# A change to a kernel

A Trainium2 kernel in raw Bass. Each change is traced through the code before it is run; then its result is given, and at the end why.

## The inputs

From the reference program:

~~~python
kernel_name = 'mk_adj_ffn_d2_adj_256_98c791'
~~~

The reference program's inputs, by name, type and shape:

~~~text
x: float32 [64, 256, 256]
adj: float32 [64, 256, 256]
nodemask: float32 [64, 256]
L0_gnn_W: float32 [256, 256]
L0_gnn_b: float32 [256]
L0_ffn_sW1: float32 [256, 256]
L0_ffn_sb1: float32 [256]
L0_ffn_sW2: float32 [256, 128]
L0_ffn_sb2: float32 [128]
L0_ffn_sW3: float32 [128, 256]
L0_ffn_sb3: float32 [256]
L0_ffn_eW1: float32 [4, 256, 128]
L0_ffn_eb1: float32 [4, 128]
L0_ffn_eW2: float32 [4, 128, 64]
L0_ffn_eb2: float32 [4, 64]
L0_ffn_eW3: float32 [4, 64, 256]
L0_ffn_eb3: float32 [4, 256]
L0_ffn_gW: float32 [256, 4]
L0_ffn_gb: float32 [4]
L1_gnn_W: float32 [256, 256]
L1_gnn_b: float32 [256]
L1_ffn_router_w: float32 [8, 256]
L1_ffn_w1: float32 [8, 256, 256]
L1_ffn_b1: float32 [8, 256]
L1_ffn_w2: float32 [8, 256, 256]
L1_ffn_b2: float32 [8, 256]
~~~

## The kernel

This version passes the check below. Parts that the changes do not touch are left out, as marked.

~~~python
from contextlib import ExitStack
import numpy as np
import concourse.bass as bass
from concourse import mybir
fp32 = mybir.dt.float32
f32r = mybir.dt.float32r
bf16 = mybir.dt.bfloat16
i32 = mybir.dt.int32
ALU = mybir.AluOpType
ACT = mybir.ActivationFunctionType
AX = mybir.AxisListType
P = 128
GRAPHS, N, D = 64, 256, 256
TOK = GRAPHS * N
T = 4
PT = T * P
PAIRS = GRAPHS // 2
RING = 4
KD = D // P
E0, E1 = 4, 8
EH1, EH2 = 128, 64
LN_EPS, DEG_EPS = 1e-5, 1e-8
KEY_FLOOR = -88.0
ROW = D + 4
CAP = TOK + P
NJ = TOK // P + E1
TILES = 2 * NJ
R = 2 * E1
SKIP = 1 << 16
C_ID, C_TRI, C_SEL, C_MH, C_ML = 0, 128, 256, 512, 513
C_REV8, C_REV4, C_CAP, C_TOK, C_J, C_PAD = 514, 522, 526, 526 + R, 530 + R, 530 + R + NJ
C_ALL = C_PAD + ROW
def constants():
# ... lines 34 to 46 left out
    c[:, C_CAP:C_CAP + R] = np.tile(CAP * np.arange(E1), 2)
# ... lines 48 to 51 left out
JOBS = [
# ... lines 53 to 58 left out
SPLIT = {j for j, _ in JOBS if j[:2] in ("xT", "AT", "T0", "T1", "S1", "S2", "E1") and not j.startswith("xT3")}
BANK, USE, HI_USE, USES, HI_USES = {}, {}, {}, [0] * 8, [0] * 8
# ... lines 61 to 75 left out
LOW_ROW = 32
def build(nc, a, out):
    routed = [nc.dram_tensor(f"routed{r}", (E1 * CAP + E1 * P, ROW), fp32, kind="Internal").ap() for r in range(2)]
    bias_parts = nc.dram_tensor("bias_parts", (2, 2 * E1, D), fp32, kind="Internal").ap()
    ctx = ExitStack()
    with ctx:
        def sem(name):
            return ctx.enter_context(nc.semaphore(name))
        def keep(name, shape, dt=fp32, stack=ctx):
            return stack.enter_context(nc.sbuf_tensor(name, shape, dt))
# ... lines 86 to 99 left out
        tok = keep("tok", [P, T])
# ... lines 101 to 118 left out
        A = ExitStack()
        def ka(name, shape, dt=fp32):
            return keep(name, shape, dt, A)
        xnY = ka("xnY", [P, T, D])
        xThY, xTlY = ka("xThY", [P, KD, PT], f32r), ka("xTlY", [P, KD, PT], f32r)
        ThY, TlY = ka("ThY", [P, T, D], f32r), ka("TlY", [P, T, D], f32r)
        xT3 = ka("xT3", [P, KD, PT])
        xo = ka("xo", [P, T, D])
        pay = [ka(f"pay_{s}", [P, T, ROW]) for s in range(2)]
        x = [ka(f"x_{s}", [P, T, D]) for s in range(RING)]
        adj = [ka(f"adj_{s}", [P, T, N]) for s in range(2)]
        ATh = [ka(f"ATh_{s}", [P, 2, 2, N], f32r) for s in range(RING)]
        ATl = [ka(f"ATl_{s}", [P, 2, 2, N], f32r) for s in range(RING)]
        junk = ka("junk", [P, T, N], bf16)
# ... lines 133 to 144 left out
        mv = {q: ka("mv" + q, [P, T, 2]) for q in "0123"}
        vp = {q: ka("vp" + q, [P, 16]) for q in "0123"}
        rs = {q: ka("rs" + q, [P, 16]) for q in "0123"}
# ... lines 148 to 156 left out
        C = ExitStack()
        tab_i = keep("tab_i", [P, 2 * TILES], i32, C)
        tab_f = keep("tab_f", [P, 2 * TILES], fp32, C)
        def kc(name, shape, dt=fp32):
            return keep(name, shape, dt, C)
        WC = 2 * KD * D
        b1r = kc("b1r", [P, 2 * E1 * D], f32r)
        U, UT, V2 = 8, 2, 2
        UNITS = TILES // UT
        TURNS_C = UNITS // U
        HALF_UNIT = NJ // UT
        wsel = [kc(f"wsel_{u}", [P, UT, 2]) for u in range(U)]
        isel = [kc(f"isel_{u}", [P, UT, 2], i32) for u in range(U)]
        S = ExitStack()
        keep("leaving", [P, 8 * E1 * P], fp32, S)
        mstage = keep("mstage", [P, E1 * WC], fp32, S)
        w1h = keep("w1h", [P, E1 * WC], f32r, S)
        B = ExitStack()
# ... lines 175 to 184 left out
        ysb = [kc(f"ysb_{u}", [P, UT, D]) for u in range(U)]
        scratch.append([kc(n, [P, NJ, E1]) for n in ("ends_before_1", "jumps_1")])
        C.close()
        ps = [ctx.enter_context(nc.psum_tensor(f"bank{b}", [P, 512], fp32)) for b in range(8)]
# ... lines 189 to 196 left out
        deg_ready = sem("deg_ready")
        var_ready = {q: sem("var_ready" + q) for q in "0123"}
        rstd_ready = {q: sem("rstd_ready" + q) for q in "0123"}
        xn_ready = {q: sem("xn_ready" + q) for q in "0123"}
        nb_steps = sem("power_steps")
        scale_ready = sem("scale_ready")
        x1_ready, x3_ready, x3_summed = sem("x1_ready"), sem("x3_ready"), sem("x3_summed")
        shift_ready, exp_ready, diff_ready, exp2_ready, cb_ready = (sem(s) for s in ("shift_ready", "exp_ready", "diff_ready", "exp2_ready", "cb_ready"))
        gh_ready, gl_ready = sem("gh_ready"), sem("gl_ready")
        mask_ready, idx_ready = sem("mask_ready"), sem("idx_ready")
        choice_steps, dz_ready = sem("choice_steps"), sem("dz_ready")
        pow_ready = {q: sem("pow_ready" + q) for q in "0123"}
        st_ready, mv_ready = {q: sem("st_ready" + q) for q in "0123"}, {q: sem("mv_ready" + q) for q in "0123"}
        scattered = [sem(f"scattered{s}") for s in range(2)]
        x3_stored = sem("x3_stored")
        counts_ready, padded, table_ready = sem("counts_ready"), sem("padded"), sem("table_ready")
        m_loaded, mw_hi, mw_ready = sem("m_loaded"), sem("mw_hi"), sem("mw_ready")
        mw_loaded = [sem(f"mw_loaded{h}") for h in range(4)]
        slot_used = sem("slot_used")
        g_loaded = [sem(f"g_loaded{u}") for u in range(U)]
        returned = [sem(f"returned{u}") for u in range(U)]
        rows_full, gT_hi, gT_lo = sem("rows_full"), sem("gT_hi"), sem("gT_lo")
        hid_full, hf_ready = sem("hid_full"), sem("hf_ready")
        hidT_full, hT_hi, hT_lo = sem("hidT_full"), sem("hT_hi"), sem("hT_lo")
        out_full, y_ready, sel_ready = sem("out_full"), sem("y_ready"), sem("sel_ready")
        dve_setup, act_steps, a_done, m_clear, b_steps, mb_steps = (sem(n) for n in ("dve_setup", "act_steps", "a_done", "m_clear", "b_steps", "mb_steps"))
        mask_turned, mask_loaded, held = sem("mask_turned"), sem("mask_loaded"), sem("held")
        block = ctx.enter_context(nc.Block())
        def val(n, per, k):
            turn, a_turn, first = n
            return first * per + k if a_turn == 0 else turn * (a_turn * per) + (first * per + k)
        def ago(n, d):
            return n[0], n[1], n[2] - d
        def slot(n, ring=RING):
            return n[2] % ring
        def rows_of(n, per, count):
            return bass.ds(val(n, per, 0), count)
        def w0(half, name, lo, cols):
            c0, _ = W0[name]
            return (w0h, w0l)[half][:, c0 + lo:c0 + lo + cols]
        def b3(ap, n):
            return ap.unsqueeze(2).to_broadcast([P, T, n])
        def hold(eng):
            eng.sem_inc(held, 1)
        def loaded(engine, table, first, count, most):
            return nc.values_load_multi_w_load_instructions(table[0:1, bass.ds(first, count)], engines=(engine,), min_val=0, max_val=most)[1]
        STEPS = PAIRS + RING - 1
        FIRST = RING
        TURNS = (PAIRS - 1 - FIRST) // RING
        def over_steps(eng, step):
            for k in range(FIRST):
                step((None, 0, k))
            with eng.Fori(0, TURNS) as j:
                for u in range(RING):
                    step((j, RING, FIRST + u))
            for k in range(FIRST + TURNS * RING, STEPS):
                step((None, 0, k))
        def adj_value(n):
            return 16 * (n[2] // 2) + 16 if n[1] == 0 else n[0] * (16 * n[1] // 2) + 16 * (n[2] // 2) + 16
        def x_value(n):
            return 16 * (n[2] // RING) + 16 if n[1] == 0 else n[0] * 16 + 16 * (n[2] // RING) + 16
        def scatter_value(n):
            each = 2 * T * 16
            return each * (n[2] // 2) + each if n[1] == 0 else n[0] * (each * n[1] // 2) + each * (n[2] // 2) + each
        def active(n):
            return n[1] != 0 or 0 <= n[2] < PAIRS
        def starts(n):
            return n[2] + 1 < PAIRS if n[1] == 0 else True
        MIXED = HALF_UNIT // U
        def over_units(eng, unit, second=lambda: None):
            with eng.Fori(0, MIXED) as j:
                for u in range(U):
# ... lines 269 to 279 left out
        def unit_of(t, u, later=0):
            return t * U + (u + later)
        def in_turn(t, u, later):
            return t + (u + later) // U, (u + later) % U
        def comes(t, u, later):
            return u + later < U or not isinstance(t, int) or t < TURNS_C - 1
        @block.sync
        def _(sp):
# ... lines 288 to 306 left out
            def load(n):
                rows = rows_of(n, PT, PT)
                sp.dma_start(x[slot(n)][:, :, :], a["x"][rows, :].rearrange("(t p) f -> p t f", p=P)).then_inc(x_loaded[slot(n)], 16)
            def load_adj(n):
                rows = rows_of(n, PT, PT)
                sp.dma_start(adj[slot(n, 2)][:, :, :], a["adj"][rows, :].rearrange("(t p) f -> p t f", p=P)).then_inc(adj_loaded[slot(n, 2)], 16)
# ... lines 313 to 321 left out
            def load_experts():
                last, quarter = (None, 0, PAIRS - 1), E1 // 4
                sp.wait_ge(bank_free[BANK["M1g1"]], val(last, USES[BANK["M1g1"]], USE["M1g1"] + 1))
                for h in range(4):
                    experts = mstage[:, h * quarter * WC:(h + 1) * quarter * WC].rearrange("p (e w k n) -> p e w k n", e=quarter, w=2, k=KD)
                    for w, name in enumerate(("w1", "w2")):
                        for e in range(quarter):
                            sp.dma_start(experts[:, e, w, :, :], kp(a[name][h * quarter + e])).then_inc(mw_loaded[h], 16)
            def step(k):
# ... lines 331 to 334 left out
                    if k[1] != 0 or k[2] >= 1:
                        sp.wait_ge(bank_full[BANK["ATg1"]], val(ago(k, 1), USES[BANK["ATg1"]], USE["ATg1"]))
                        hold(sp)
                        sp.wait_ge(deg_ready, val(ago(k, 1), 1, 1))
                        hold(sp)
                    load_adj(nxt)
                if active(d):
                    sp.wait_ge(x3_summed, val(d, 1, 1))
                    hold(sp)
                    sp.dma_start(out[rows_of(d, PT, PT), :].rearrange("(t p) f -> p t f", p=P), xo[:, :, :]).then_inc(x3_stored, 16)
                if starts(k):
                    load(nxt)
            over_steps(sp, step)
            sp.wait_ge(counts_ready, 1)
            for r in range(2):
                for row in loaded(mybir.EngineType.SP, cnt_i, r * E1, E1, E1 * CAP):
                    sp.dma_start(routed[r][bass.ds(row, P), :], fillers).then_inc(padded, 16)
            for s in range(2):
                sp.wait_ge(scattered[s], (PAIRS // 2 + 1) * 2 * T * 16)
            sp.wait_ge(x3_stored, (PAIRS + 1) * 16)
            sp.sem_inc(a_done, 1)
            sp.wait_ge(m_clear, 1)
            sp.wait_ge(mb_kept, 2 * 16)
            for i, row in enumerate((0, LOW_ROW)):
                sp.dma_start(b1r[row:row + 1, :].bitcast(fp32), bias_parts[i].rearrange("(a e) n -> a (e n)", a=1)).then_inc(m_loaded, 16)
            sp.wait_ge(padded, 2 * R * 16)
            def load_unit(t, u, r):
                sp.wait_ge(slot_used, t * U + (u + 1))
                hold(sp)
                for i, row in enumerate(loaded(mybir.EngineType.SP, tab_i, t * (U * UT) + u * UT, UT, E1 * CAP + (E1 - 1) * P)):
                    sp.dma_start(g[u][:, i, :], routed[r][bass.ds(row, P), :]).then_inc(g_loaded[u], 16)
            sp.wait_ge(table_ready, 1)
            over_units(sp, load_unit, lambda: sp.wait_ge(table_ready, 2))
            for u in range(U):
                sp.wait_ge(returned[u], (TURNS_C + 1) * UT * 16)
        @block.scalar
        def _(act):
            def freed(job, n, ins):
                ins.then_inc(bank_free[BANK[job]], 1)
            def full(job, n):
                act.wait_ge(bank_full[BANK[job]], val(n, USES[BANK[job]], USE[job]))
            def high(job, n, dst, func=ACT.Copy):
                full(job, n)
                nc.scalar.activation(dst, ps[BANK[job]][:, :], func).then_inc(hi_done[BANK[job]], 1)
            def high_scaled(job, n, dst, gph, d):
                full(job, n)
                for i in range(2):
                    t = 2 * gph + i
                    ins = nc.scalar.activation(dst[:, t, :], ps[BANK[job]][:, i * D:(i + 1) * D], ACT.Copy, scale=d[:, t:t + 1])
                ins.then_inc(hi_done[BANK[job]], 1)
            def expert_out(i, n):
                job = f"EP{i}"
                full(job, n)
                nc.scalar.activation(ef[:, i, :], ps[BANK[job]][:, :], ACT.Relu, bias=eb2[:, i:i + 1]).then_inc(bank_free[BANK[job]], 1)
            def conv_out(job, n, dst, gph, d):
                full(job, n)
                for i in range(2):
                    t = 2 * gph + i
                    ins = nc.scalar.activation(dst[:, t, :], ps[BANK[job]][:, i * D:(i + 1) * D], ACT.Relu, scale=d[:, t:t + 1])
                ins.then_inc(bank_free[BANK[job]], 1)
            def norm(n, q, src, dst):
                act.wait_ge(rstd_ready[q], val(n, 1, 1))
                for t in range(T):
                    ins = nc.scalar.activation(dst[:, t, 0:D], src[:, t, :], ACT.Identity, scale=rs[q][:, t:t + 1], bias=rs[q][:, 12 + t:13 + t])
                ins.then_inc(xn_ready[q], 1)
            def degrees(n):
                act.wait_ge(adj_loaded[slot(n, 2)], adj_value(n))
                for t in range(T):
                    ins = nc.scalar.activation(junk[:, t, :], adj[slot(n, 2)][:, t, :], ACT.Copy, accum_out=deg[:, t:t + 1])
                ins.then_inc(deg_ready, 1)
            def lead_rows(n):
                for i in range(KD):
                    high(f"xT0k{i}", n, xThA[:, i, :])
            def lead_adj(n):
                for q in range(2):
                    high(f"ATg{q}", n, ATh[slot(n)][:, q, :, :].rearrange("p a b -> p (a b)"))
            def router_in(n, i):
                job = f"xT3k{i}"
                full(job, n)
                nc.scalar.activation(xT3[:, i, :], ps[BANK[job]][:, :], ACT.Copy).then_inc(bank_free[BANK[job]], 1)
            def step(k):
                a, b, c, d, nxt = k, ago(k, 1), ago(k, 2), ago(k, 3), ago(k, -1)
                A, B, C_, D_ = active(a), active(b), active(c), active(d)
# ... lines 418 to 499 left out
            for b in range(2):
                act.dma_start(eb2[:, b:b + 1], a["eb2"].rearrange("e (g a) -> (e g) a", a=1)[b * P:(b + 1) * P, :]).then_inc(bias_loaded, 16)
            act.dma_start(gb[:, :], a["gb"].rearrange("(a n) -> a n", a=1).to_broadcast([P, E0])).then_inc(bias_loaded, 16)
            for w, name in enumerate(("b1", "b2")):
                act.dma_start(mb_stage[w * E1:(w + 1) * E1, :], a[name]).then_inc(bias_loaded, 16)
            degrees((None, 0, 0))
            act.wait_ge(w_loaded, 16 * 16)
            for i in range(4):
                cols = slice(i * W0_COLS // 4, (i + 1) * W0_COLS // 4)
                nc.scalar.activation(w0h[:, cols], stage[:, cols], ACT.Copy).then_inc(w_hi, 1)
            act.wait_ge(mb_kept, 2 * 16)
            over_steps(act, step)
            quarter = E1 // 4
            for h in range(4):
                act.wait_ge(mw_loaded[h], 16 * 2 * quarter)
                cols = slice(h * quarter * WC, (h + 1) * quarter * WC)
                nc.scalar.activation(w1h[:, cols], mstage[:, cols], ACT.Copy).then_inc(mw_hi, 1)
            act.sem_inc(y_ready, V2)
            def rows_high(t, u, later):
                n, v = unit_of(t, u, later), (u + later) % V2
                act.wait_ge(rows_full, n + 1)
                nc.scalar.activation(gTh[v][:, :], ps[v][:, :], ACT.Copy).then_inc(gT_hi, 1)
            def gelu(t, u, later):
                n, v = unit_of(t, u, later), (u + later) % V2
                act.wait_ge(hid_full, n + 1)
                nc.scalar.activation(hf[v][:, :], ps[2 + v][:, :], ACT.Gelu).then_inc(hf_ready, 1)
            def hidden_high(t, u):
                n, v = unit_of(t, u), u % V2
                act.wait_ge(hidT_full, n + 1)
                nc.scalar.activation(hTh[v][:, :], ps[4 + v][:, :], ACT.Copy).then_inc(hT_hi, 1)
            def weighted(t, u):
                n, v = unit_of(t, u), u % V2
                act.wait_ge(out_full, n + 1)
                act.wait_ge(sel_ready, n + 1)
                act.wait_ge(returned[u], t * (UT * 16) + UT * 16)
                for i in range(UT):
                    ins = nc.scalar.activation(ysb[u][:, i, :], ps[6 + v][:, i * D:(i + 1) * D], ACT.Copy, scale=wsel[u][:, i, 0:1])
                ins.then_inc(y_ready, 1)
            def unit(t, u, r):
                hidden_high(t, u)
                if comes(t, u, 1):
                    gelu(t, u, 1)
                if comes(t, u, 2):
                    rows_high(t, u, 2)
                weighted(t, u)
            rows_high(0, 0, 0)
            rows_high(0, 0, 1)
            gelu(0, 0, 0)
            over_units(act, unit)
        @block.vector
        def _(dve):
            V = nc.vector
            def low(job, n, dst, hi, op=None):
                dve.wait_ge(hi_done[BANK[job]], val(n, HI_USES[BANK[job]], HI_USE[job]))
                bank = ps[BANK[job]]
                if op is None:
                    ins = V.tensor_tensor(dst, bank[:, :], hi, ALU.subtract)
                else:
                    ins = V.scalar_tensor_tensor(out=dst, in0=bank[:, :], scalar=0.0, in1=hi, op0=op, op1=ALU.subtract)
                ins.then_inc(bank_free[BANK[job]], 1)
            def low_scaled(job, n, dst, hi, gph, d):
                dve.wait_ge(hi_done[BANK[job]], val(n, HI_USES[BANK[job]], HI_USE[job]))
                for i in range(2):
                    t = 2 * gph + i
                    ins = V.scalar_tensor_tensor(out=dst[:, t, :], in0=ps[BANK[job]][:, i * D:(i + 1) * D], scalar=d[:, t:t + 1],
                                                 in1=hi[:, t, :].bitcast(fp32), op0=ALU.mult, op1=ALU.subtract)
                ins.then_inc(bank_free[BANK[job]], 1)
            def stats(n, q, src):
                for t in range(T):
                    ins = V.bn_stats(st[q][:, t, :], src[:, t, :])
                ins.then_inc(st_ready[q], 1)
                dve.wait_ge(st_ready[q], val(n, 1, 1))
                hold(dve)
                for t in range(T):
                    ins = V.bn_aggr(mv[q][:, t, :], st[q][:, t, :])
                ins.then_inc(mv_ready[q], 1)
                dve.wait_ge(mv_ready[q], val(n, 1, 1))
                V.tensor_scalar(vp[q][:, 12:16], mv[q][:, :, 0], -1.0, None, ALU.mult)
                V.tensor_scalar(vp[q][:, 0:T], mv[q][:, :, 1], LN_EPS, None, ALU.add).then_inc(var_ready[q], 1)
            def degree_factors(n):
                dve.wait_ge(deg_ready, val(n, 1, 1))
                V.tensor_scalar(dz[:, :], deg[:, :], 0.0, None, ALU.is_equal).then_inc(dz_ready, 1)
                dve.wait_ge(dz_ready, val(n, 1, 1))
                V.tensor_tensor(vp["0"][:, 4:8], deg[:, :], dz[:, :], ALU.add)
                V.tensor_scalar(nz[:, :], dz[:, :], -1.0, 1.0, ALU.mult, ALU.add)
                V.tensor_scalar(vp["0"][:, 8:12], deg[:, :], 1.0, DEG_EPS, ALU.add, ALU.add).then_inc(var_ready["0"], 1)
            def scales(n):
                dve.wait_ge(rstd_ready["0"], val(n, 1, 1))
                s = slot(n)
                V.tensor_tensor(dsc[s][:, 0, :], rs["0"][:, 4:8], nz[:, :], ALU.mult)
                V.tensor_copy(dsc[s][:, 1, :], rs["0"][:, 8:12])
                V.tensor_tensor(dsc[s][:, 2, :], rs["0"][:, 8:12], mask_cols[:, rows_of(n, T, T)], ALU.mult).then_inc(scale_ready, 1)
            CHOICE_STEPS = 33
            def choices(b, d, B, D_):
                k = [0]
                def after(ins):
                    k[0] += 1
                    ins.then_inc(choice_steps, 1)
                def settle():
                    dve.wait_ge(choice_steps, val(b, CHOICE_STEPS, k[0]))
                r8 = cst[:, C_REV8:C_REV8 + E1].unsqueeze(1).to_broadcast([P, 2 * T, E1])
                b8 = lambda ap: ap.unsqueeze(2).to_broadcast([P, 2 * T, E1])
                F = slice(None)
                if B:
                    job = "GL"
                    dve.wait_ge(bank_full[BANK[job]], val(b, USES[BANK[job]], USE[job]))
                    V.tensor_tensor(ch["lg"][:, 0:T, 0:E0], ps[BANK[job]][:, 0:T * E0].rearrange("p (t e) -> p t e", t=T),
                                    gb[:, :].unsqueeze(1).to_broadcast([P, T, E0]), ALU.add).then_inc(bank_free[BANK[job]], 1)
                    dve.wait_ge(bank_free[BANK[job]], val(b, USES[BANK[job]], USE[job] + 1))
                if D_:
# ... lines 610 to 618 left out
                settle()
                V.tensor_scalar(ch["key"][:, :, :], ch["r1"][:, :, :], KEY_FLOOR, None, ALU.max).then_inc(shift_ready, 1)
                dve.wait_ge(shift_ready, val(b, 1, 1))
                after(V.scalar_tensor_tensor(out=ch["r1"][:, :, :], in0=ch["key"][:, :, :], scalar=0.0, in1=r8, op0=ALU.is_equal, op1=ALU.mult))
# ... lines 623 to 680 left out
                if D_:
                    s = slot(d, 2)
                    after(V.tensor_tensor(rt["q1"][:, :, :], ch["c"][:, T:2 * T, :], ch["oh1"][:, T:2 * T, :], ALU.mult))
                    after(V.tensor_tensor(rt["q2"][:, :, :], ch["c"][:, T:2 * T, :], ch["oh2"][:, T:2 * T, :], ALU.mult))
                    settle()
                    after(V.reduce_sum(pay[s][:, :, D:D + 1], rt["q1"][:, :, :], axis=AX.X))
                    after(V.reduce_sum(pay[s][:, :, D + 1:D + 2], rt["q2"][:, :, :], axis=AX.X))
                    after(V.tensor_copy(pay[s][:, :, D + 2:ROW], tok[:, :].unsqueeze(2).to_broadcast([P, T, 2])))
                    settle()
                    job = "POS"
                    dve.wait_ge(bank_full[BANK[job]], val(d, USES[BANK[job]], USE[job]))
                    after(V.tensor_tensor(rt["pos"][:, :, :], ps[BANK[job]][:, 0:T * R].rearrange("p (t e) -> p t e", t=T),
                                          base[:, :].unsqueeze(1).to_broadcast([P, T, R]), ALU.add))
                    settle()
                    after(V.tensor_tensor(rt["q1"][:, :, :], rt["pos"][:, :, 0:E1], ch["oh1"][:, T:2 * T, :], ALU.mult))
                    after(V.tensor_tensor(rt["q2"][:, :, :], rt["pos"][:, :, E1:R], ch["oh2"][:, T:2 * T, :], ALU.mult))
                    V.tensor_tensor(base[:, :], ps[BANK[job]][:, T * R:(T + 1) * R], base[:, :], ALU.add).then_inc(bank_free[BANK[job]], 1)
                    after(V.tensor_scalar(tok[:, :], tok[:, :], float(PT), None, ALU.add))
                    yield
                    settle()
                    after(V.reduce_sum(idx_f[:, 0, :], rt["q1"][:, :, :], axis=AX.X))
                    after(V.reduce_sum(idx_f[:, 1, :], rt["q2"][:, :, :], axis=AX.X))
                    settle()
                    V.tensor_copy(idx[s][:, :, :], idx_f[:, :, :]).then_inc(idx_ready, 1)
                else:
                    V.sem_inc(choice_steps, 11)
                    k[0] += 11
                assert k[0] == CHOICE_STEPS, k[0]
            def lead_rows(n):
                for i in range(KD):
                    low(f"xT0k{i}", n, xTlA[:, i, :], xThA[:, i, :].bitcast(fp32))
            def lead_adj(n):
                flat = lambda t, q: t[slot(n)][:, q, :, :].rearrange("p a b -> p (a b)")
                for q in range(2):
                    low(f"ATg{q}", n, flat(ATl, q), flat(ATh, q).bitcast(fp32))
            def step(k):
                a, b, c, d, nxt = k, ago(k, 1), ago(k, 2), ago(k, 3), ago(k, -1)
                A, B, C_, D_ = active(a), active(b), active(c), active(d)
# ... lines 719 to 848 left out
            def b_step(ins):
                k[0] += 1
                ins.then_inc(b_steps, 1)
                dve.wait_ge(b_steps, k[0])
# ... lines 853 to 866 left out
            def make_table(r):
                ends_before, jumps = scratch[r]
                b_step(V.tensor_tensor(ends_before[:, :, :], cst[:, C_J:C_J + NJ].unsqueeze(2).to_broadcast([P, NJ, E1]),
                                       rows_to[:, r, :].unsqueeze(1).to_broadcast([P, NJ, E1]), ALU.is_ge))
                b_step(V.tensor_tensor(jumps[:, :, :], ends_before[:, :, :], jump[:, r, :].unsqueeze(1).to_broadcast([P, NJ, E1]), ALU.mult))
                firsts, experts = (tab_f[:, h * TILES + r * NJ:h * TILES + (r + 1) * NJ] for h in range(2))
                b_step(V.reduce_sum(firsts, jumps[:, :, :], axis=AX.X))
                b_step(V.reduce_sum(experts, ends_before[:, :, 0:E1 - 1], axis=AX.X))
                b_step(V.tensor_tensor(firsts, firsts, cst[:, C_J:C_J + NJ], ALU.add))
                for h, part in enumerate((firsts, experts)):
                    ins = V.tensor_copy(tab_i[:, h * TILES + r * NJ:h * TILES + (r + 1) * NJ], part)
                ins.then_inc(table_ready, 1)
# ... lines 879 to 885 left out
            def rows_low(t, u, later):
                n, v = unit_of(t, u, later), (u + later) % V2
                dve.wait_ge(gT_hi, n + 1)
                V.tensor_tensor(gTl[v][:, :], ps[v][:, :], gTh[v][:, :].bitcast(fp32), ALU.subtract).then_inc(gT_lo, 1)
            def hidden_low(t, u):
                n, v = unit_of(t, u), u % V2
                dve.wait_ge(hT_hi, n + 1)
                V.tensor_tensor(hTl[v][:, :], ps[4 + v][:, :], hTh[v][:, :].bitcast(fp32), ALU.subtract).then_inc(hT_lo, 1)
            def select(t, u, r):
                n = unit_of(t, u)
                dve.wait_ge(returned[u], t * (UT * 16) + UT * 16)
                V.tensor_copy(isel[u][:, :, 0:1], g[u][:, :, D + 2:D + 3])
                V.tensor_copy(wsel[u][:, :, 0:1], g[u][:, :, D + r:D + r + 1]).then_inc(sel_ready, 1)
                dve.wait_ge(sel_ready, n + 1)
                V.sem_inc(slot_used, 1)
            def unit(t, u, r):
                hidden_low(t, u)
                select(t, u, r)
                if comes(t, u, 2):
                    rows_low(t, u, 2)
            rows_low(0, 0, 0)
            rows_low(0, 0, 1)
            make_table(1)
            over_units(dve, unit)
        @block.gpsimd
        def _(pool):
            G = nc.gpsimd
            for s in range(2):
                pool.dma_start(idx_credit[:, 2 * s:2 * s + 2], a["consts"][:, 0:2]).then_inc(scattered[s], 2 * T * 16)
            for u in range(U):
                pool.dma_start(idx_credit[:, 4 + 2 * u:6 + 2 * u], a["consts"][:, 0:2]).then_inc(returned[u], UT * 16)
            pool.wait_ge(dve_setup, 3)
            G.sem_inc(x3_stored, 16)
            def power(n, q, cols):
                per = 2 if q == "0" else 1
                pool.wait_ge(var_ready[q], val(n, per, per))
                G.tensor_tensor(rs[q][:, 0:cols], vp[q][:, 0:cols], minus_half[:, 0:cols], ALU.pow).then_inc(pow_ready[q], 1)
                pool.wait_ge(pow_ready[q], val(n, 1, 1))
                G.tensor_tensor(rs[q][:, 12:16], vp[q][:, 12:16], rs[q][:, 0:T], ALU.mult).then_inc(rstd_ready[q], 1)
            def residual(n, name, add, ready):
                for q in range(2):
                    job = f"{name}g{q}"
                    pool.wait_ge(bank_free[BANK[job]], val(n, USES[BANK[job]], USE[job] + 1))
                    half = lambda b: b[:, 2 * q:2 * q + 2, :].rearrange("p a b -> p (a b)")
                    G.tensor_tensor(half(x[slot(n)]), half(x[slot(n)]), half(add), ALU.add).then_inc(ready, 1)
            def send(n):
                pool.wait_ge(idx_ready, val(n, 1, 1))
                hold(pool)
                s = slot(n, 2)
                for t in range(T):
                    for i in range(2):
                        G.indirect_dma_start(out=routed[i], out_offset=bass.IndirectOffsetOnAxis(ap=idx[s][:, i, t:t + 1], axis=0),
                                             in_=pay[s][:, t, :], in_offset=None).then_inc(scattered[s], 16)
            def step(k):
                a, b, c, d, e, nxt = k, ago(k, 1), ago(k, 2), ago(k, 3), ago(k, 4), ago(k, -1)
                A, B, C_, D_ = active(a), active(b), active(c), active(d)
                if k[1] == 0 and k[2] == 0:
                    power(a, "0", 12)
                if C_:
                    power(c, "2", T)
                if D_:
                    pool.wait_ge(xn_ready["3"], val(d, 1, 1))
                    pool.wait_ge(x3_stored, val(d, 16, 16))
                    G.tensor_tensor(xo[:, :, :], x[slot(d)][:, :, :], pay[slot(d, 2)][:, :, 0:D], ALU.add).then_inc(x3_summed, 1)
                if active(e):
                    send(e)
                if A:
                    residual(a, "M0", xnA, x1_ready)
                if starts(k):
                    power(nxt, "0", 12)
# ... lines 956 to 960 left out
            over_steps(pool, step)
            pool.wait_ge(mask_ready, PAIRS)
            G.memset(b1r[:, :].bitcast(fp32), 0.0).then_inc(m_clear, 1)
            send((None, 0, PAIRS - 1))
            def send_back(t, u, r):
                pool.wait_ge(y_ready, unit_of(t, u) + (V2 + 1))
                hold(pool)
                for i in range(UT):
                    G.indirect_dma_start(out=out, out_offset=bass.IndirectOffsetOnAxis(ap=isel[u][:, i, 0:1], axis=0),
                                         in_=ysb[u][:, i, :], in_offset=None, bounds_check=TOK - 1, oob_is_err=False,
                                         compute_op=ALU.add).then_inc(returned[u], 16)
            def all_returned():
                for u in range(U):
                    turns = MIXED + (1 if u < HALF_UNIT - MIXED * U else 0)
                    pool.wait_ge(returned[u], (turns + 1) * UT * 16)
            over_units(pool, send_back, all_returned)
        @block.tensor
        def _(pe):
            mm, turn = nc.tensor.matmul, nc.tensor.transpose
            ident = cst[:, C_ID:C_ID + P]
            def free(job, n):
                pe.wait_ge(bank_free[BANK[job]], val(n, USES[BANK[job]], USE[job]))
            def read_out(job, n):
                pe.wait_ge(bank_free[BANK[job]], val(n, USES[BANK[job]], USE[job] + 1))
            def filled(job, ins):
                ins.then_inc(bank_full[BANK[job]], 1)
            def mm3(o, left, right, start, stop):
                mm(o, left[0], right[0], start=start, stop=False)
                mm(o, left[0], right[1], start=False, stop=False)
                return mm(o, left[1], right[0], start=False, stop=stop)
            def W(name, lo, cols):
                return w0(0, name, lo, cols), w0(1, name, lo, cols)
            def transposes(n, name, src, blocks=range(KD)):
                for k in blocks:
                    job = f"{name}k{k}"
                    free(job, n)
                    for t in range(T):
                        ins = turn(ps[BANK[job]][:, t * P:(t + 1) * P], src[:, t, k * P:(k + 1) * P], ident)
                    filled(job, ins)
            def linear(n, name, xt, h, l, w, bias, graphs=range(2)):
                if 0 in graphs:
                    read_out(f"{xt}k1", n)
# ... lines 1003 to 1027 left out
            def dense(n, job, weights, rights, bias):
                free(job, n)
                o = ps[BANK[job]][:, :]
                if bias is not None:
                    mm(o, brow[:, bias:bias + P], ones_r[:, :], start=True, stop=False)
                for k, (w, x_) in enumerate(zip(weights, rights)):
                    ins = mm3(o, w, x_, bias is None and k == 0, k == len(weights) - 1)
                filled(job, ins)
            def experts_in(n, i):
                e_blocks = [W("eW1", i * D + k * EH1, EH1) for k in range(KD)]
                dense(n, f"E1e{i}", e_blocks, [(xThB[:, k, :], xTlB[:, k, :]) for k in range(KD)], B0["eb1"] + i * EH1)
            def experts_mid(n, i):
                for e in range(2):
                    read_out(f"E1e{2 * i + e}", n)
                dense(n, f"EP{i}", [W("eW2", (2 * i + e) * P, P) for e in range(2)], [H[(2 * (i + 1) + e) % 4] for e in range(2)], None)
            H = [(hh[:, m, :], hl[:, m, :]) for m in range(4)]
            def lead_rows(n):
                pe.wait_ge(xn_ready["0"], val(n, 1, 1))
                transposes(n, "xT0", xnA)
            def lead_adj(n):
                pe.wait_ge(adj_loaded[slot(n, 2)], adj_value(n))
                for q in range(2):
                    job = f"ATg{q}"
                    free(job, n)
                    for jb in range(2):
                        for i in range(2):
                            ins = turn(ps[BANK[job]][:, jb * N + i * P:jb * N + (i + 1) * P], adj[slot(n, 2)][:, 2 * q + i, jb * P:(jb + 1) * P], ident)
                    filled(job, ins)
            def step(k):
                a, b, c, d, nxt = k, ago(k, 1), ago(k, 2), ago(k, 3), ago(k, -1)
                A, B, C_, D_ = active(a), active(b), active(c), active(d)
# ... lines 1059 to 1165 left out
            def turned(bank, src, full):
                for i in range(UT):
                    for k in range(KD):
                        c0 = (i * KD + k) * P
                        ins = turn(ps[bank][:, c0:c0 + P], src(i, k), ident)
                ins.then_inc(full, 1)
            def experts_of(t, u):
                return loaded(mybir.EngineType.PE, tab_i, t * (U * UT) + (TILES + u * UT), UT, E1 - 1)
            def product(bank, w, h, l, experts, full):
                for i, e in enumerate(experts):
                    o = ps[bank][:, i * D:(i + 1) * D]
                    mm(o, ones_r[:, 0:P], b1r[:, bass.ds(e * D + w * E1 * D, D)], start=True, stop=False)
                    for k in range(KD):
                        cols = slice((i * KD + k) * P, (i * KD + k + 1) * P)
                        c = bass.ds(e * WC + (w * KD + k) * D, D)
                        ins = mm3(o, (h[:, cols], l[:, cols]), (w1h[:, c], w1l[:, c]), False, k == KD - 1)
                ins.then_inc(full, 1)
            def rows_turned(t, u, later):
                tt, uu = in_turn(t, u, later)
                pe.wait_ge(g_loaded[uu], tt * (UT * 16) + UT * 16)
                turned(uu % V2, lambda i, k: g[uu][:, i, k * P:(k + 1) * P], rows_full)
            def first_product(t, u, later, experts):
                v = (u + later) % V2
                pe.wait_ge(gT_lo, unit_of(t, u, later) + 1)
                product(2 + v, 0, gTh[v], gTl[v], experts, hid_full)
            def hidden_turned(t, u):
                v = u % V2
                pe.wait_ge(hf_ready, unit_of(t, u) + 1)
                turned(4 + v, lambda i, k: hf[v][:, (i * KD + k) * P:(i * KD + k + 1) * P], hidT_full)
            def second_product(t, u, experts):
                v = u % V2
                pe.wait_ge(hT_lo, unit_of(t, u) + 1)
                pe.wait_ge(y_ready, unit_of(t, u) + 1)
                product(6 + v, 1, hTh[v], hTl[v], experts, out_full)
            held_experts = [None]
            def unit(t, u, r):
                mine = held_experts[0] if u else experts_of(t, 0)
                hidden_turned(t, u)
                if comes(t, u, 1):
                    held_experts[0] = experts_of(*in_turn(t, u, 1))
                    first_product(t, u, 1, held_experts[0])
                if comes(t, u, 2):
                    rows_turned(t, u, 2)
                second_product(t, u, mine)
# ... lines 1210 to 1215 left out
def kernel(x, adj, nodemask, L0_gnn_W, L0_gnn_b, L0_ffn_sW1, L0_ffn_sb1, L0_ffn_sW2, L0_ffn_sb2, L0_ffn_sW3, L0_ffn_sb3,
# ... lines 1217 to 1232 left out
    a = {n: nc.dram_tensor("in_" + n, v.shape, mybir.dt.from_np(v.dtype), kind="ExternalInput").ap() for n, v in arrays.items()}
    out = nc.dram_tensor("out", (TOK, D), fp32, kind="ExternalOutput").ap()
# ... lines 1235 to 1238 left out
~~~

## The check

Each version is built for the chip and then run in the instruction-level simulator with its race detector on. The run must end, and the outputs must be finite and agree with the reference within bounds. A version can fail by a data race, a semaphore race, a deadlock, NaN or inf, wrong values, a read of memory that it has not written, or a refusal by the build. The simulator fills memory that was never written with NaN and refuses most reads of bytes that still belong to an earlier tile.

## Change 1, to the kernel above

~~~diff
--- before.py
+++ after.py
@@ -21,7 +21,7 @@
 EH1, EH2 = 128, 64
 LN_EPS, DEG_EPS = 1e-5, 1e-8
 KEY_FLOOR = -88.0
-ROW = D + 4
+ROW = D + 5
 CAP = TOK + P
 NJ = TOK // P + E1
 TILES = 2 * NJ
@@ -123,7 +123,7 @@
         xThY, xTlY = ka("xThY", [P, KD, PT], f32r), ka("xTlY", [P, KD, PT], f32r)
         ThY, TlY = ka("ThY", [P, T, D], f32r), ka("TlY", [P, T, D], f32r)
         xT3 = ka("xT3", [P, KD, PT])
-        xo = ka("xo", [P, T, D])
+        ka("staged_biases", [P, T, D])
         pay = [ka(f"pay_{s}", [P, T, ROW]) for s in range(2)]
         x = [ka(f"x_{s}", [P, T, D]) for s in range(RING)]
         adj = [ka(f"adj_{s}", [P, T, N]) for s in range(2)]
@@ -165,7 +165,6 @@
         UNITS = TILES // UT
         TURNS_C = UNITS // U
         HALF_UNIT = NJ // UT
-        wsel = [kc(f"wsel_{u}", [P, UT, 2]) for u in range(U)]
         isel = [kc(f"isel_{u}", [P, UT, 2], i32) for u in range(U)]
         S = ExitStack()
         keep("leaving", [P, 8 * E1 * P], fp32, S)
@@ -200,7 +199,7 @@
         xn_ready = {q: sem("xn_ready" + q) for q in "0123"}
         nb_steps = sem("power_steps")
         scale_ready = sem("scale_ready")
-        x1_ready, x3_ready, x3_summed = sem("x1_ready"), sem("x3_ready"), sem("x3_summed")
+        x1_ready, x3_ready = sem("x1_ready"), sem("x3_ready")
         shift_ready, exp_ready, diff_ready, exp2_ready, cb_ready = (sem(s) for s in ("shift_ready", "exp_ready", "diff_ready", "exp2_ready", "cb_ready"))
         gh_ready, gl_ready = sem("gh_ready"), sem("gl_ready")
         mask_ready, idx_ready = sem("mask_ready"), sem("idx_ready")
@@ -208,7 +207,6 @@
         pow_ready = {q: sem("pow_ready" + q) for q in "0123"}
         st_ready, mv_ready = {q: sem("st_ready" + q) for q in "0123"}, {q: sem("mv_ready" + q) for q in "0123"}
         scattered = [sem(f"scattered{s}") for s in range(2)]
-        x3_stored = sem("x3_stored")
         counts_ready, padded, table_ready = sem("counts_ready"), sem("padded"), sem("table_ready")
         m_loaded, mw_hi, mw_ready = sem("m_loaded"), sem("mw_hi"), sem("mw_ready")
         mw_loaded = [sem(f"mw_loaded{h}") for h in range(4)]
@@ -218,7 +216,7 @@
         rows_full, gT_hi, gT_lo = sem("rows_full"), sem("gT_hi"), sem("gT_lo")
         hid_full, hf_ready = sem("hid_full"), sem("hf_ready")
         hidT_full, hT_hi, hT_lo = sem("hidT_full"), sem("hT_hi"), sem("hT_lo")
-        out_full, y_ready, sel_ready = sem("out_full"), sem("y_ready"), sem("sel_ready")
+        out_full, y_scaled, y_ready, sel_ready = sem("out_full"), sem("y_scaled"), sem("y_ready"), sem("sel_ready")
         dve_setup, act_steps, a_done, m_clear, b_steps, mb_steps = (sem(n) for n in ("dve_setup", "act_steps", "a_done", "m_clear", "b_steps", "mb_steps"))
         mask_turned, mask_loaded, held = sem("mask_turned"), sem("mask_loaded"), sem("held")
         block = ctx.enter_context(nc.Block())
@@ -338,11 +336,10 @@
                         sp.wait_ge(deg_ready, val(ago(k, 1), 1, 1))
                         hold(sp)
                     load_adj(nxt)
-                if active(d):
-                    sp.wait_ge(x3_summed, val(d, 1, 1))
-                    hold(sp)
-                    sp.dma_start(out[rows_of(d, PT, PT), :].rearrange("(t p) f -> p t f", p=P), xo[:, :, :]).then_inc(x3_stored, 16)
                 if starts(k):
+                    if active(d):
+                        sp.wait_ge(xn_ready["3"], val(d, 1, 1))
+                        hold(sp)
                     load(nxt)
             over_steps(sp, step)
             sp.wait_ge(counts_ready, 1)
@@ -351,7 +348,6 @@
                     sp.dma_start(routed[r][bass.ds(row, P), :], fillers).then_inc(padded, 16)
             for s in range(2):
                 sp.wait_ge(scattered[s], (PAIRS // 2 + 1) * 2 * T * 16)
-            sp.wait_ge(x3_stored, (PAIRS + 1) * 16)
             sp.sem_inc(a_done, 1)
             sp.wait_ge(m_clear, 1)
             sp.wait_ge(mb_kept, 2 * 16)
@@ -527,21 +523,25 @@
                 n, v = unit_of(t, u), u % V2
                 act.wait_ge(hidT_full, n + 1)
                 nc.scalar.activation(hTh[v][:, :], ps[4 + v][:, :], ACT.Copy).then_inc(hT_hi, 1)
-            def weighted(t, u):
+            def weighted(t, u, r):
                 n, v = unit_of(t, u), u % V2
                 act.wait_ge(out_full, n + 1)
-                act.wait_ge(sel_ready, n + 1)
-                act.wait_ge(returned[u], t * (UT * 16) + UT * 16)
                 for i in range(UT):
-                    ins = nc.scalar.activation(ysb[u][:, i, :], ps[6 + v][:, i * D:(i + 1) * D], ACT.Copy, scale=wsel[u][:, i, 0:1])
-                ins.then_inc(y_ready, 1)
+                    half = ps[6 + v][:, i * D:(i + 1) * D]
+                    if r == 0:
+                        ins = nc.scalar.activation(half, half, ACT.Identity, scale=g[u][:, i, D:D + 1], bias=g[u][:, i, D + 4:D + 5])
+                    else:
+                        if i == 0:
+                            act.wait_ge(returned[u], t * (UT * 16) + UT * 16)
+                        ins = nc.scalar.activation(ysb[u][:, i, :], half, ACT.Copy, scale=g[u][:, i, D + 1:D + 2])
+                ins.then_inc(y_scaled if r == 0 else y_ready, 1)
             def unit(t, u, r):
                 hidden_high(t, u)
                 if comes(t, u, 1):
                     gelu(t, u, 1)
                 if comes(t, u, 2):
                     rows_high(t, u, 2)
-                weighted(t, u)
+                weighted(t, u, r)
             rows_high(0, 0, 0)
             rows_high(0, 0, 1)
             gelu(0, 0, 0)
@@ -589,7 +589,7 @@
                 V.tensor_tensor(dsc[s][:, 0, :], rs["0"][:, 4:8], nz[:, :], ALU.mult)
                 V.tensor_copy(dsc[s][:, 1, :], rs["0"][:, 8:12])
                 V.tensor_tensor(dsc[s][:, 2, :], rs["0"][:, 8:12], mask_cols[:, rows_of(n, T, T)], ALU.mult).then_inc(scale_ready, 1)
-            CHOICE_STEPS = 33
+            CHOICE_STEPS = 36
             def choices(b, d, B, D_):
                 k = [0]
                 def after(ins):
@@ -685,7 +685,10 @@
                     settle()
                     after(V.reduce_sum(pay[s][:, :, D:D + 1], rt["q1"][:, :, :], axis=AX.X))
                     after(V.reduce_sum(pay[s][:, :, D + 1:D + 2], rt["q2"][:, :, :], axis=AX.X))
-                    after(V.tensor_copy(pay[s][:, :, D + 2:ROW], tok[:, :].unsqueeze(2).to_broadcast([P, T, 2])))
+                    after(V.tensor_copy(pay[s][:, :, D + 2:D + 3], tok[:, :].unsqueeze(2)))
+                    dve.wait_ge(rstd_ready["3"], val(d, 1, 1))
+                    after(V.tensor_tensor(pay[s][:, :, D + 3:D + 4], vp["3"][:, 0:T].unsqueeze(2), rs["3"][:, 0:T].unsqueeze(2), ALU.mult))
+                    after(V.tensor_copy(pay[s][:, :, D + 4:D + 5], mv["3"][:, :, 0:1]))
                     settle()
                     job = "POS"
                     dve.wait_ge(bank_full[BANK[job]], val(d, USES[BANK[job]], USE[job]))
@@ -696,6 +699,7 @@
                     after(V.tensor_tensor(rt["q2"][:, :, :], rt["pos"][:, :, E1:R], ch["oh2"][:, T:2 * T, :], ALU.mult))
                     V.tensor_tensor(base[:, :], ps[BANK[job]][:, T * R:(T + 1) * R], base[:, :], ALU.add).then_inc(bank_free[BANK[job]], 1)
                     after(V.tensor_scalar(tok[:, :], tok[:, :], float(PT), None, ALU.add))
+                    after(V.tensor_scalar(pay[s][:, :, D + 3:D + 4], pay[s][:, :, D + 3:D + 4], 1.0, None, ALU.add))
                     yield
                     settle()
                     after(V.reduce_sum(idx_f[:, 0, :], rt["q1"][:, :, :], axis=AX.X))
@@ -703,8 +707,8 @@
                     settle()
                     V.tensor_copy(idx[s][:, :, :], idx_f[:, :, :]).then_inc(idx_ready, 1)
                 else:
-                    V.sem_inc(choice_steps, 11)
-                    k[0] += 11
+                    V.sem_inc(choice_steps, 14)
+                    k[0] += 14
                 assert k[0] == CHOICE_STEPS, k[0]
             def lead_rows(n):
                 for i in range(KD):
@@ -891,18 +895,23 @@
                 n, v = unit_of(t, u), u % V2
                 dve.wait_ge(hT_hi, n + 1)
                 V.tensor_tensor(hTl[v][:, :], ps[4 + v][:, :], hTh[v][:, :].bitcast(fp32), ALU.subtract).then_inc(hT_lo, 1)
-            def select(t, u, r):
+            def finish(t, u, r):
                 n = unit_of(t, u)
                 dve.wait_ge(returned[u], t * (UT * 16) + UT * 16)
-                V.tensor_copy(isel[u][:, :, 0:1], g[u][:, :, D + 2:D + 3])
-                V.tensor_copy(wsel[u][:, :, 0:1], g[u][:, :, D + r:D + r + 1]).then_inc(sel_ready, 1)
-                dve.wait_ge(sel_ready, n + 1)
+                V.tensor_copy(isel[u][:, :, 0:1], g[u][:, :, D + 2:D + 3]).then_inc(sel_ready, 1)
+                if r == 0:
+                    dve.wait_ge(y_scaled, n + 1)
+                    for i in range(UT):
+                        ins = V.scalar_tensor_tensor(out=ysb[u][:, i, :], in0=g[u][:, i, 0:D], scalar=g[u][:, i, D + 3:D + 4],
+                                                     in1=ps[6 + u % V2][:, i * D:(i + 1) * D], op0=ALU.mult, op1=ALU.add)
+                    ins.then_inc(y_ready, 1)
+                dve.wait_ge(y_ready, n + (V2 + 1))
                 V.sem_inc(slot_used, 1)
             def unit(t, u, r):
                 hidden_low(t, u)
-                select(t, u, r)
                 if comes(t, u, 2):
                     rows_low(t, u, 2)
+                finish(t, u, r)
             rows_low(0, 0, 0)
             rows_low(0, 0, 1)
             make_table(1)
@@ -915,7 +924,6 @@
             for u in range(U):
                 pool.dma_start(idx_credit[:, 4 + 2 * u:6 + 2 * u], a["consts"][:, 0:2]).then_inc(returned[u], UT * 16)
             pool.wait_ge(dve_setup, 3)
-            G.sem_inc(x3_stored, 16)
             def power(n, q, cols):
                 per = 2 if q == "0" else 1
                 pool.wait_ge(var_ready[q], val(n, per, per))
@@ -943,10 +951,6 @@
                     power(a, "0", 12)
                 if C_:
                     power(c, "2", T)
-                if D_:
-                    pool.wait_ge(xn_ready["3"], val(d, 1, 1))
-                    pool.wait_ge(x3_stored, val(d, 16, 16))
-                    G.tensor_tensor(xo[:, :, :], x[slot(d)][:, :, :], pay[slot(d, 2)][:, :, 0:D], ALU.add).then_inc(x3_summed, 1)
                 if active(e):
                     send(e)
                 if A:
@@ -966,9 +970,13 @@
                 pool.wait_ge(y_ready, unit_of(t, u) + (V2 + 1))
                 hold(pool)
                 for i in range(UT):
-                    G.indirect_dma_start(out=out, out_offset=bass.IndirectOffsetOnAxis(ap=isel[u][:, i, 0:1], axis=0),
-                                         in_=ysb[u][:, i, :], in_offset=None, bounds_check=TOK - 1, oob_is_err=False,
-                                         compute_op=ALU.add).then_inc(returned[u], 16)
+                    at = bass.IndirectOffsetOnAxis(ap=isel[u][:, i, 0:1], axis=0)
+                    if r == 0:
+                        G.indirect_dma_start(out=out, out_offset=at, in_=ysb[u][:, i, :], in_offset=None,
+                                             bounds_check=TOK - 1, oob_is_err=False).then_inc(returned[u], 16)
+                    else:
+                        G.indirect_dma_start(out=out, out_offset=at, in_=ysb[u][:, i, :], in_offset=None,
+                                             bounds_check=TOK - 1, oob_is_err=False, compute_op=ALU.add).then_inc(returned[u], 16)
             def all_returned():
                 for u in range(U):
                     turns = MIXED + (1 if u < HALF_UNIT - MIXED * U else 0)
~~~

### Trace

1. The hunks, in the diff's order.
 - `ROW` goes from 260 to 261. This widens `pay`, `routed`, `C_ALL` and presumably `g`.
 - `xo` is replaced by an unnamed-in-code buffer of equal size, `staged_biases`.
 - The `wsel` buffers are gone (8 of [P,2,2] fp32).
 - Semaphores: `x3_summed` and `x3_stored` are removed, `y_scaled` is added.
 - SP: the store of `xo` to `out` goes. `load(nxt)` now waits on `xn_ready["3"]` of d. The final `x3_stored` wait goes.
 - ACT `weighted`: r==0 scales banks 6/7 in place from `g` columns D and D+4. r==1 writes `ysb` from `g` column D+1. The `sel_ready` wait is removed, and `returned` is awaited only for r==1.
 - DVE `choices`: payload columns D+2, D+3 and D+4, with 36 steps and 14 in the else branch.
 - DVE `finish` replaces `select` and runs after `rows_low`. For r==0 it writes `ysb` and increments `y_ready`.
 - Pool: the x3 sum and its credit go. `send_back` overwrites for r==0 and accumulates for r==1.

2. Arithmetic. `norm` gives xn = x*rs + rs*(-mean). Column D+3 is (var+eps)*(var+eps)^-0.5 = std, later plus 1. Column D+4 is the mean. Round 0 gives xn*(1+std) + (w*y + mean) = xn + x3 + w*y, which equals the old `xo` plus the first contribution. Round 1 adds the second contribution. The formula holds.

3. Step count. Old D_ tail: q1, q2, two sums, tok copy, pos, q1, q2, tok add, two idx sums = 11. New: two more payload writes and the +1, so 14, and 33+3 = 36. The `settle()` before `POS` stands between writing D+3 and reading it back. The `settle()` after `yield` stands before the `idx` copy that raises `idx_ready`, so `send` sees the new columns.

4. Do `rs["3"]`, `vp["3"]` and `mv["3"]` still hold pair d when read? `rstd_ready["3"]` is waited at val(d,1,1). The place of `stats(...,"3")` for the following pair is in the left-out part of `step`, so no finding can be made from it. The printed wait covers the RAW on `rs`.

5. Space and overlay. `pay` grows 2*16 = 32 bytes and `wsel` frees 128. Counting from the start of A, the printed buffers put the end of `x` at 28672+8352+16384 = 53408. In C: 4352+16384+128 for `isel`, plus 32768 for `leaving`, puts `mstage` at 53632 if both stacks begin at one address and nothing is padded. The early expert load would still start beyond `x`, by 224 bytes.

6. Reload of `x`. At k=3, nxt=4 uses slot 0, and d=0 is its last user. The Pool reader of `x` is removed, leaving ACT's norm 3 as the last reader. The `xn_ready["3"]` wait precedes `load(nxt)`. For the final pairs nothing reloads `x`; SP's `scattered` waits follow `idx_ready`, which passes through `POS`.

7. Is every row of `out` written before round 1 accumulates? NJ=136, HALF_UNIT=68, MIXED=8. Units 0..67 are round 0, and `all_returned` waits (9+1)*32=320 for u<4 and (8+1)*32=288 for the rest. `over_units` is partly left out, but it receives `all_returned` as its `second`. Given that placement, all overwrites land before the first add.

8. `y_ready` now has two incrementing engines. Could ACT's increment for unit 68 stand in for DVE's at unit 67? DVE's `finish(67)` increments and then waits for 70, before `hidden_low(68)` raises `hT_lo` to 69. PE needs that for `second_product(68)`, and ACT needs `out_full` 69. ACT therefore cannot overtake; this suspicion closes on `pe.wait_ge(hT_lo, unit_of(t, u) + 1)`.

9. Deadlock from the new DVE order. At unit 10, DVE does `hidden_low(10)`, `rows_low(12)`, then waits `y_scaled` 11. ACT needs `gelu(11)`, hence PE `first_product(11)` and `gT_lo` 12, given in DVE's unit 9. ACT's `rows_high(12)` needs `rows_full` 13; PE issues `rows_turned(12)` before `second_product(10)`. No cycle appears within these lines.

10. Bank 6+v in round 0. PE fills it, ACT waits `out_full` and rewrites it in fp32, and DVE waits `y_scaled`. PE's next use two units later waits `y_ready`, which DVE raises after its read. The Trainium skill's PSUM page allows ScalarE and VectorE to write 4-byte data there, and its bank × quadrant collision rule is met by this chain. The DVE instruction has one PSUM tensor input only.

11. `ysb` and `g`. Round 0: DVE waits `returned[u]` before rewriting `ysb`. Round 1: ACT waits the same. At unit 68 (t=8, u=4) that is 288. SP may reload `g[u]` only after `slot_used`, which follows `dve.wait_ge(y_ready, n + (V2 + 1))`, so ACT's reads of gates are finished.

12. `isel`, round 0. DVE writes it, then issues both `scalar_tensor_tensor` instructions and raises `y_ready` from the last. Pool's `pool.wait_ge(y_ready, unit_of(t, u) + (V2 + 1))` therefore follows a later completion of DVE, the engine that wrote the offsets.

13. `isel`, round 1, unit 68. DVE order is `hidden_low(68)`, `rows_low(70)`, wait `returned[4]` 288, then `V.tensor_copy(isel[u]...).then_inc(sel_ready, 1)`. The increment Pool waits for (71) now comes from ACT: `ins.then_inc(y_scaled if r == 0 else y_ready, 1)`. ACT's waits are `out_full` 69 and `returned[4]` 288. `out_full` 69 goes back to `hT_lo` 69, which DVE raised before the copy. Formerly `act.wait_ge(sel_ready, n + 1)` linked the copy to `y_ready`; that line is removed.

14. Is there another path from the copy to Pool's indirect DMA? `send_back` waits only `y_ready`, then calls `hold`. DVE's `slot_used` reaches SP and a later load, not this unit's scatter. DVE's wait on `y_ready` 71 points the other way. ACT's `rows_high(70)` needs `rows_full` 71, with no dependence on DVE's `finish(68)`. No printed line waits on `sel_ready` any more. The copy of `isel[4]` and the DMA's read of it as offsets are unordered, and this repeats for all 68 units of round 1. With ill timing, offsets of unit 60 would be used.

15. Weighing. Steps 2 to 12 close or rest on left-out lines. Step 13 is a missing edge on every schedule, between a DVE write and Pool's DMA read of `isel`. Even when the copy happens to be early enough for right values, the race detector would have no ordering to accept. The forecast is a data race at the start of the second round.

Verdict before the run: it fails with a data race (chance of passing: 6 in 100).

### Result

The version failed with a data race.

~~~text
RaceCondition: Single-core race (core 0)
READ(isel_4) without proper synchronization with prior op WRITE(isel_4) which is DVE instruction #4328, but this READ is only synchronized with DVE instructions through #4326.
Prior Instruction I-6595 : DVE TensorCopy wait:S[returned4]>=288 out=[dt.int32@isel_4_set:[[4, 128], [2, 2]]] in=[dt.float32@g_4_set+258:[[522, 128], [261, 2]]]  update:S[sel_ready]++1
Current Instruction I-7584 :  PL DMACopy out=[dt.float32@out_set:[[256, 16384], [1, 256]]] in=[dt.float32@ysb_4_set:[[512, 128], [1, 256]], dt.int32@isel_4_set:[[4, 128], [1, 1]], R[Pool_val_16383_7582]] queue=qPoolDynamic mode=Copy oob_is_err=False cce_op=AluOpType.add single_packet=False ant_dge_precooked=False  update:S[returned4]+=16
~~~

## Trying a fix

Steps 13 and 14 found this fault: DVE's #4328 writes `isel_4` after `returned4` reaches 288, while Pool's accumulating DMA is synchronized only through #4326. A wait on `sel_ready` in ACT restores the edge, and also orders that copy's read of `g[u]` before `slot_used`; a Pool wait would not.

~~~diff
--- before.py
+++ after.py
@@ -533,4 +533,5 @@
                     else:
                         if i == 0:
+                            act.wait_ge(sel_ready, n + 1)
                             act.wait_ge(returned[u], t * (UT * 16) + UT * 16)
                         ins = nc.scalar.activation(ysb[u][:, i, :], half, ACT.Copy, scale=g[u][:, i, D + 1:D + 2])
~~~

In round 1 ACT's `y_ready` now follows DVE's copy, so both Pool's scatter and DVE's `slot_used` are ordered behind it. `sel_ready` rises once per unit in both rounds, so `n + 1` is the right count. No cycle is expected: ACT issues `rows_high` two units ahead before this wait, and DVE raises `sel_ready` before it waits on `y_ready`. The remaining risk is wrong values or a later race that the early stop hid. Chance of passing: 86 in 100.

The patched version passed the check.

The pass confirms, in the simulator, that the restored wait orders the copy before Pool's scatter; the patched version was not run on a chip. No run isolates the reload of `g[u]`, so that half rests on the code. The patch cures the fault. In round 1 ACT's scaling can no longer run ahead of DVE's copy. Another place is a `sel_ready` wait in Pool, with a second in DVE before `slot_used`.

## Why change 1 failed

Engines synchronise only through semaphores, as the Trainium skill's overview says, so a write on DVE needs a chain of waits to Pool's read. Before the change, `act.wait_ge(sel_ready, n + 1)` supplied it in both rounds, and `dve.wait_ge(sel_ready, n + 1)` held `slot_used` behind the copy. A chip would be exposed too: a late copy leaves old offsets, so rows are added to the wrong tokens. How often is not run.

The trace in hindsight. Steps 13 and 14 decided it, with the right unit, values and removed wait. The recount agrees: 68 units per round, 14 and 36 choice steps, 53408 against 53632 bytes. Step 11 is incomplete: it clears "ACT's reads of gates" but leaves out DVE's own read of `g[u]` by the round 1 copy, which `slot_used` did not cover. In the patched version ACT's wait puts that read before `y_ready`, and so before `slot_used`. Steps 4, 5, 6 and 7 rested partly on left-out lines. The patched version's pass supports the payload arithmetic, the rerouted `y_ready` and the unit order in the simulator.

To carry over. When a producer's increment moves to another engine in one branch, or a consumer's wait is dropped as unneeded, list every buffer that wait also covered. Here the `sel_ready` wait ordered `isel` for Pool's DMA as well as `wsel` for ACT.
